# A change to a kernel

A Trainium2 kernel in raw Bass. Each change is traced through the code before it is run; then its result is given, and at the end why.

## The inputs

From the reference program:

~~~python
kernel_name = 'mk_cond_seq_d1_seqx_r4_5a38b0'
_drawn_inputs = setup_inputs
def setup_inputs(seed: int=0):
    np.random.seed(seed)
    _w = jnp.asarray
    def _rec_inputs():
        import jax
        import jax.numpy as jnp
        _rk = jax.random.key(seed)
        x = -0.0003929 + 0.9999 * jax.random.normal(jax.random.fold_in(_rk, 1), (16, 256, 256), jnp.float32)
        _lenS = 256 - jax.random.randint(jax.random.fold_in(_rk, 7), (16,), 0, max(1, 256 // 4) + 1, jnp.int32)
        _lenS2 = 256 - jax.random.randint(jax.random.fold_in(_rk, 8), (16,), 0, max(1, 256 // 4) + 1, jnp.int32)
        cond_256 = -0.0209273 + 1.04763 * jax.random.normal(jax.random.fold_in(_rk, 11), (16, 64), jnp.float32)
        return (x, cond_256)
    x, cond_256 = _rec_inputs()
    def _L0_cond_setup():
        import jax, jax.numpy as jnp
        import numpy as np
        EPS = 1e-06
        def act_quant(x):
            scale = 127.0 / jnp.clip(jnp.max(jnp.abs(x), axis=-1, keepdims=True), 1e-05, None)
            return jnp.clip(jnp.round(x * scale), -128.0, 127.0) / scale
        def weight_quant(w):
            scale = 1.0 / jnp.clip(jnp.mean(jnp.abs(w)), 1e-05, None)
            return jnp.clip(jnp.round(w * scale), -1.0, 1.0) / scale
        key = jax.random.key(seed)
        k0, k1, k2, k3, k4 = jax.random.split(key, 5)
        B, S, D, FF, C = (4, 1024, 256, 1024, 64)
        return {'x': jax.random.normal(k0, (B, S, D), jnp.float32), 'cond': jax.random.normal(k1, (B, C), jnp.float32), 'norm_w': jax.random.normal(k2, (D, C), jnp.float32) * 0.02, 'up_w': jax.random.normal(k3, (2 * FF, D), jnp.float32) * 0.02, 'down_w': jax.random.normal(k4, (D, FF), jnp.float32) * 0.02}
    _L0_cond_all = _L0_cond_setup()
    _L0_cond_in = {k: v for k, v in _L0_cond_all.items() if k in ('norm_w', 'up_w', 'down_w')}
    del _L0_cond_all
    return {'x': x, 'cond_256': cond_256, 'L0_cond_norm_w': _L0_cond_in['norm_w'], 'L0_cond_up_w': _L0_cond_in['up_w'], 'L0_cond_down_w': _L0_cond_in['down_w']}
def setup_inputs(seed=0):
    import zlib
    import numpy as np
    out = dict(_drawn_inputs(seed))
    spreads = {}
    factors = {'cond_256': 8.0, 'L0_cond_norm_w': 8.0}
    for name, (base, spread) in spreads.items():
        noise = np.random.default_rng([zlib.crc32(name.encode()), seed]).standard_normal(out[name].shape)
        drawn = base * np.exp(spread * noise) if base else spread * noise
        out[name] = jnp.asarray(drawn.astype(out[name].dtype))
    for name, factor in factors.items():
        out[name] = (out[name] * factor).astype(out[name].dtype)
    return out
~~~

## The kernel

This version passes the check below.

~~~python
from contextlib import ExitStack
import concourse.bass as bass
from concourse import mybir
P = 128
F32 = mybir.dt.float32
F32R = mybir.dt.float32r
BF16 = mybir.dt.bfloat16
I32 = mybir.dt.int32
ALU = mybir.AluOpType
ACT = mybir.ActivationFunctionType
AX = mybir.AxisListType
EPS = 1e-6
CLIP = 1e-5
QMAX = 127.0
ROUND = 1.5 * 2.0 ** 23
RSQRT_SEED = float(0x5F3759DF)
RSQRT_STEPS = 3
def gated_ffn(nc, x_rows, x_cols, cond_t, norm_t, up_t, down_t, out_rows):
    bodies, _, K, body_tokens = x_cols.shape
    batches, _, per_batch, D = x_rows.shape
    C = cond_t.shape[0]
    UP_BLOCKS, BLOCK = up_t.shape[1], up_t.shape[3]
    HALVES = UP_BLOCKS // 2
    FF = HALVES * BLOCK
    FCH = FF // P
    TILES = body_tokens // P
    ROWS = TILES // per_batch
    TOK = per_batch * P
    assert K * P == D and FCH * P == FF and bodies * ROWS == batches
    with ExitStack() as ctx:
        def sb(name, shape, dt):
            return ctx.enter_context(nc.sbuf_tensor(name, shape, dt))
        def psum(name, shape, dt):
            return ctx.enter_context(nc.psum_tensor(name, shape, dt))
        def sem(name):
            return ctx.enter_context(nc.semaphore(name))
        x_sb = sb("x_sb", [P, batches, per_batch, D], F32)
        xt_sb = sb("xt_sb", [P, bodies, K, body_tokens], F32)
        up_sb = sb("up_sb", [P, UP_BLOCKS, K, BLOCK], F32)
        down_sb = sb("down_sb", [P, FCH, D], F32)
        cond_sb = sb("cond_sb", [C, batches], F32)
        norm_sb = sb("norm_sb", [C, K, P], F32)
        up_hi = sb("up_hi", [P, UP_BLOCKS, K, BLOCK], F32R)
        up_lo = sb("up_lo", [P, UP_BLOCKS, K, BLOCK], F32R)
        xs_hi = sb("xs_hi", [P, ROWS, K, TOK], F32R)
        xs_lo = sb("xs_lo", [P, ROWS, K, TOK], F32R)
        down_round = sb("down_round", [P, FCH, D], F32)
        down_abs = sb("down_abs", [P, FCH, D], F32)
        down_q = sb("down_q", [P, FCH, D], BF16)
        h_q = sb("h_q", [P, 2, FCH, P], BF16)
        gelu = sb("gelu", [P, HALVES, BLOCK], F32)
        h = sb("h", [P, 2, FF + 1], F32)
        h_round = sb("h_round", [P, 2, FF], F32)
        h_int = sb("h_int", [P, 2, FF], BF16)
        scale_sb = sb("scale_sb", [P, K, batches], F32)
        ones = sb("ones", [P, P], F32)
        round_bias = sb("round_bias", [P, 1], F32)
        square = sb("square", [P, TILES, D], F32)
        sumsq = sb("sumsq", [P, TILES], F32)
        ms = sb("ms", [P, TILES], F32)
        rs = sb("rs", [P, TILES], F32)
        rs_quant = sb("rs_quant", [P, TILES], F32)
        rs_next = sb("rs_next", [P, TILES], F32)
        newton = sb("newton", [P, TILES], F32)
        absmax = sb("absmax", [P, 1], F32)
        rowmax = sb("rowmax", [P, 2], F32)
        inverse = sb("inverse", [P, 1], F32)
        quant = sb("quant", [P, 2], F32)
        dequant = sb("dequant", [P, 2], F32)
        down_sum = sb("down_sum", [P, 1], F32)
        down_mean = sb("down_mean", [P, 1], F32)
        down_scale = sb("down_scale", [P, 1], F32)
        down_factor = sb("down_factor", [P, 1], F32)
        gate_ps = [psum(f"gate_ps{c}", [P, BLOCK], F32) for c in range(HALVES)]
        val_ps = [psum(f"val_ps{c}", [P, BLOCK], F32) for c in range(HALVES)]
        setup_ps = psum("setup_ps", [P, 512], F32)
        y_ps = [psum(f"y_ps{n}", [P, 512], F32) for n in range(2)]
        cond_loaded = sem("cond_loaded")
        up_loaded = [sem(f"up_loaded{n}") for n in range(UP_BLOCKS)]
        down_loaded = sem("down_loaded")
        xt_first_loaded = sem("xt_first_loaded")
        xt_loaded = sem("xt_loaded")
        x_loaded = sem("x_loaded")
        stored = sem("stored")
        sp_passed = sem("sp_passed")
        pool_passed = sem("pool_passed")
        ones_ready = sem("ones_ready")
        bias_ready = sem("bias_ready")
        scale_ps_ready = sem("scale_ps_ready")
        scale_ready = sem("scale_ready")
        up_hi_ready = sem("up_hi_ready")
        up_lo_ready = sem("up_lo_ready")
        down_sum_ready = sem("down_sum_ready")
        down_sum_ps_ready = sem("down_sum_ps_ready")
        down_step = sem("down_step")
        down_scale_ready = sem("down_scale_ready")
        down_round_ready = sem("down_round_ready")
        down_q_ready = sem("down_q_ready")
        sumsq_ready = sem("sumsq_ready")
        newton_step = sem("newton_step")
        ms_ready = sem("ms_ready")
        rs_ready = sem("rs_ready")
        xs_hi_ready = sem("xs_hi_ready")
        xs_ready = sem("xs_ready")
        gate_ready = sem("gate_ready")
        val_ready = sem("val_ready")
        gelu_ready = sem("gelu_ready")
        h_ready = sem("h_ready")
        absmax_ready = sem("absmax_ready")
        rowmax_ready = sem("rowmax_ready")
        inverse_ready = sem("inverse_ready")
        quant_ready = sem("quant_ready")
        dequant_ready = sem("dequant_ready")
        round_ready = sem("round_ready")
        h_int_ready = sem("h_int_ready")
        turned = [sem(f"turned{n}") for n in range(2)]
        y_ready = sem("y_ready")
        y_done = sem("y_done")
        block = ctx.enter_context(nc.Block())
        def wait_alone(engine, semaphore, value, passed):
            engine.wait_ge(semaphore, value)
            engine.sem_inc(passed, 1)
        def of_slot(i, j):
            return i * (TILES // 2) + j // 2
        def before(i, j):
            return (i, j - 1) if j >= 1 else (i - 1, j - 1 + TILES)
        def two_before(i, j):
            return before(*before(i, j))
        @block.sync
        def _(sp):
            def load_body(i):
                sp.wait_ge(xt_loaded, 16 * i)
                sp.wait_ge(x_loaded, 16 * i)
                sp.dma_start(xt_sb[:, bass.ds(i, 1), :, :].rearrange("p o k t -> p (o k t)"),
                             x_cols[bass.ds(i, 1)].rearrange("o p k t -> p (o k t)"))\
                    .then_inc(xt_loaded, 16)
                sp.dma_start(x_sb[:, bass.ds(i * ROWS, ROWS), :, :],
                             x_rows[bass.ds(i * ROWS, ROWS)].rearrange("b p j d -> p b j d"))\
                    .then_inc(x_loaded, 16)
            def store_row(b):
                sp.wait_ge(y_done, (b + 1) * per_batch)
                sp.dma_start(out_rows[bass.ds(b, 1)].rearrange("o p j d -> (o p) (j d)"),
                             x_sb[:, bass.ds(b, 1), :, :].rearrange("p o j d -> p (o j d)")).then_inc(stored, 16)
            def turn(t, slot, reused):
                if reused:
                    wait_alone(sp, y_ready, t - 1, sp_passed)
                wait_alone(sp, h_int_ready, t + 1, sp_passed)
                sp.dma_start_transpose(h_q[:, slot, :, :], h_int[:, slot, :]).then_inc(turned[slot], 16)
            def body(i, first, load):
                if load:
                    load_body(i + 2)
                for j in range(TILES):
                    turn(i * TILES + j, j % 2, not (first and j < 2))
                    if j % per_batch == 1 and not (first and j == 1):
                        store_row(i * ROWS + j // per_batch - 1)
            sp.dma_start(cond_sb[:, :], cond_t).then_inc(cond_loaded, 16)
            sp.dma_start(norm_sb[:, :, :], norm_t).then_inc(cond_loaded, 16)
            sp.dma_start(xt_sb[:, 0, :, 0:TOK], x_cols[0, :, :, 0:TOK]).then_inc(xt_first_loaded, 16)
            sp.dma_start(up_sb[:, 0, :, :], up_t[:, 0, :, :]).then_inc(up_loaded[0], 16)
            sp.dma_start(x_sb[:, 0:ROWS, :, :], x_rows[0:ROWS].rearrange("b p j d -> p b j d"))\
                .then_inc(x_loaded, 16)
            for n in range(1, UP_BLOCKS):
                sp.dma_start(up_sb[:, n, :, :], up_t[:, n, :, :]).then_inc(up_loaded[n], 16)
            sp.dma_start(down_sb[:, :, :], down_t).then_inc(down_loaded, 16)
            sp.dma_start(xt_sb[:, 0, :, TOK:body_tokens], x_cols[0, :, :, TOK:body_tokens]).then_inc(xt_loaded, 16)
            load_body(1)
            body(0, True, True)
            with sp.Fori(1, bodies - 2) as i:
                body(i, False, True)
            body(bodies - 2, False, False)
            body(bodies - 1, False, False)
            store_row(batches - 1)
            sp.wait_ge(stored, 16 * batches)
        @block.gpsimd
        def _(pool):
            def rsqrt(i):
                v, y = ms[:, :], rs_next[:, :]
                steps = 1 + 4 * RSQRT_STEPS
                pool_wait(sumsq_ready, (i + 1) * TILES)
                nc.gpsimd.tensor_scalar(v, sumsq[:, :], 1.0 / D, EPS, ALU.mult, ALU.add).then_inc(ms_ready, 1)
                pool_wait(ms_ready, i + 1)
                nc.gpsimd.tensor_scalar(y.bitcast(I32), v.bitcast(I32), -0.5, RSQRT_SEED, ALU.mult, ALU.add)\
                    .then_inc(newton_step, 1)
                for n in range(RSQRT_STEPS):
                    at = i * steps + 4 * n
                    pool_wait(newton_step, at + 1)
                    nc.gpsimd.tensor_tensor(newton[:, :], y, y, ALU.mult).then_inc(newton_step, 1)
                    pool_wait(newton_step, at + 2)
                    nc.gpsimd.tensor_tensor(newton[:, :], newton[:, :], v, ALU.mult).then_inc(newton_step, 1)
                    pool_wait(newton_step, at + 3)
                    nc.gpsimd.tensor_scalar(newton[:, :], newton[:, :], -0.5, 1.5, ALU.mult, ALU.add)\
                        .then_inc(newton_step, 1)
                    pool_wait(newton_step, at + 4)
                    nc.gpsimd.tensor_tensor(y, newton[:, :], y, ALU.mult).then_inc(newton_step, 1)
                pool_wait(newton_step, (i + 1) * steps)
            def use_rs(tiles):
                nc.gpsimd.tensor_scalar(rs_quant[:, tiles], rs_next[:, tiles], QMAX, None, ALU.mult)\
                    .then_inc(rs_ready, 1)
                nc.gpsimd.tensor_copy(rs[:, tiles], rs_next[:, tiles]).then_inc(rs_ready, 1)
            def pool_wait(semaphore, value):
                wait_alone(pool, semaphore, value, pool_passed)
            nc.gpsimd.memset(ones[:, :], 1.0).then_inc(ones_ready, 1)
            nc.gpsimd.memset(round_bias[:, :], ROUND).then_inc(bias_ready, 1)
            rsqrt(0)
            use_rs(slice(0, TILES - 1))
            use_rs(slice(TILES - 1, TILES))
            pool.wait_ge(down_loaded, 16)
            pool.wait_ge(down_scale_ready, 1)
            nc.gpsimd.tensor_scalar(down_round[:, :, :], down_sb[:, :, :], down_scale[:, :], ROUND,
                                    ALU.mult, ALU.add).then_inc(down_round_ready, 1)
            pool.wait_ge(down_round_ready, 1)
            nc.gpsimd.tensor_scalar(down_round[:, :, :], down_round[:, :, :], ROUND + 1.0, ROUND - 1.0,
                                    ALU.min, ALU.max).then_inc(down_round_ready, 1)
            pool.wait_ge(down_round_ready, 2)
            nc.gpsimd.tensor_scalar(down_q[:, :, :], down_round[:, :, :], 1.0, -ROUND, ALU.mult, ALU.add)\
                .then_inc(down_q_ready, 1)
            with pool.Fori(1, bodies) as i:
                rsqrt(i)
                pool_wait(quant_ready, i * TILES - 1)
                use_rs(slice(0, TILES - 1))
                pool_wait(quant_ready, i * TILES)
                use_rs(slice(TILES - 1, TILES))
        @block.tensor
        def _(pe):
            def parts(b_slot, j):
                tokens = slice((j % per_batch) * P, (j % per_batch + 1) * P)
                for k in range(K):
                    yield k, xs_hi[:, b_slot, k, tokens], up_hi
                    yield k, xs_hi[:, b_slot, k, tokens], up_lo
                    yield k, xs_lo[:, b_slot, k, tokens], up_hi
            def up_product(out, j, n, done):
                every = list(parts(j // per_batch, j))
                for m, (k, x_part, up_part) in enumerate(every):
                    mm = nc.tensor.matmul(out[:, :], x_part, up_part[:, n, k, :],
                                          start=(m == 0), stop=(m == len(every) - 1))
                mm.then_inc(done, 1)
            def gate_half(i, j, c, first):
                t = i * TILES + j
                if first and j == 0:
                    pe.wait_ge(up_hi_ready, 2 * c + 1)
                    pe.wait_ge(up_lo_ready, 2 * c + 1)
                else:
                    pe.wait_ge(gelu_ready, HALVES * (t - 1) + c + 1)
                up_product(gate_ps[c], j, 2 * c, gate_ready)
            def val_half(i, j, c, first):
                t = i * TILES + j
                if first and j == 0:
                    pe.wait_ge(up_hi_ready, 2 * c + 2)
                    pe.wait_ge(up_lo_ready, 2 * c + 2)
                else:
                    pe.wait_ge(h_ready, HALVES * (t - 1) + c + 1)
                up_product(val_ps[c], j, 2 * c + 1, val_ready)
            def down_product(i, j, reused):
                t, slot = i * TILES + j, j % 2
                pe.wait_ge(turned[slot], 16 * (of_slot(i, j) + 1))
                if reused:
                    pe.wait_ge(y_done, t - 1)
                for n in range(FCH):
                    mm = nc.tensor.matmul(y_ps[slot][:, 0:D], h_q[:, slot, n, :], down_q[:, n, :],
                                          start=(n == 0), stop=(n == FCH - 1))
                mm.then_inc(y_ready, 1)
            def body(i, first):
                for j in range(TILES):
                    t = i * TILES + j
                    if j % per_batch == 0:
                        pe.wait_ge(xs_ready, i * ROWS + j // per_batch + 1)
                    gate_half(i, j, 0, first)
                    if first and j == 1:
                        pe.wait_ge(ones_ready, 1)
                        pe.wait_ge(down_sum_ready, 1)
                        nc.tensor.matmul(setup_ps[:, 0:1], ones[:, :], down_sum[:, :], start=True, stop=True)\
                            .then_inc(down_sum_ps_ready, 1)
                    val_half(i, j, 0, first)
                    if not (first and j < 2):
                        if first and j == 2:
                            pe.wait_ge(down_q_ready, 1)
                        down_product(*two_before(i, j), not (first and j < 4))
                    gate_half(i, j, 1, first)
                    val_half(i, j, 1, first)
            pe.wait_ge(cond_loaded, 32)
            for k in range(K):
                mm = nc.tensor.matmul(setup_ps[:, k * batches:(k + 1) * batches], norm_sb[:, k, :], cond_sb[:, :],
                                      start=True, stop=True)
            mm.then_inc(scale_ps_ready, 1)
            body(0, True)
            with pe.Fori(1, bodies) as i:
                body(i, False)
            down_product(bodies - 1, TILES - 2, True)
            down_product(bodies - 1, TILES - 1, True)
        @block.scalar
        def _(act):
            def sum_of_squares(i, j):
                row = x_sb[:, bass.ds(i * ROWS + j // per_batch, 1), j % per_batch, :]\
                    .rearrange("p o d -> p (o d)")
                nc.scalar.activation(square[:, j, :], row, ACT.Square,
                                     accum_out=sumsq[:, j:j + 1]).then_inc(sumsq_ready, 1)
            def gelu_half(i, j, c, first):
                t = i * TILES + j
                act.wait_ge(gate_ready, HALVES * t + c + 1)
                if c == 0 and j in (0, TILES - 1):
                    act.wait_ge(rs_ready, 4 * i + (2 if j == 0 else 4))
                if not (first and j == 0):
                    act.wait_ge(h_ready, HALVES * (t - 1) + c + 1)
                nc.scalar.activation(gelu[:, c, :], gate_ps[c][:, :], ACT.Gelu,
                                     scale=rs[:, j:j + 1]).then_inc(gelu_ready, 1)
            def round_rows(t, slot, reused):
                act.wait_ge(quant_ready, t + 1)
                if reused:
                    act.wait_ge(h_int_ready, t - 1)
                nc.scalar.activation(h_round[:, slot, :], h[:, slot, 0:FF], ACT.Identity,
                                     scale=quant[:, slot:slot + 1], bias=round_bias[:, :])\
                    .then_inc(round_ready, 1)
            def body(i, first, last):
                for j in range(TILES):
                    t = i * TILES + j
                    if j == 0 and not last:
                        act.wait_ge(x_loaded, 16 * (i + 2))
                        act.wait_ge(ms_ready, i + 1)
                    gelu_half(i, j, 0, first)
                    if first and j == 0:
                        act.wait_ge(down_loaded, 16)
                        nc.scalar.activation(down_abs[:, :, :], down_sb[:, :, :], ACT.Abs,
                                             accum_out=down_sum[:, :]).then_inc(down_sum_ready, 1)
                    if not (first and j == 0):
                        round_rows(t - 1, (j - 1) % 2, not (first and j < 3))
                    if j < TILES // 2 and not last:
                        sum_of_squares(i + 1, 2 * j)
                        sum_of_squares(i + 1, 2 * j + 1)
                    gelu_half(i, j, 1, first)
            for n in range(UP_BLOCKS):
                act.wait_ge(up_loaded[n], 16)
                nc.scalar.activation(up_hi[:, n, :, :], up_sb[:, n, :, :], ACT.Copy).then_inc(up_hi_ready, 1)
                if n == 0:
                    act.wait_ge(x_loaded, 16)
                    for j in range(TILES):
                        sum_of_squares(0, j)
            act.wait_ge(bias_ready, 1)
            body(0, True, False)
            with act.Fori(1, bodies - 1) as i:
                body(i, False, False)
            body(bodies - 1, False, True)
            last = bodies * TILES - 1
            round_rows(last, last % 2, True)
        @block.vector
        def _(dve):
            def scaled_parts(i, row, reused):
                b = i * ROWS + row
                if reused:
                    dve.wait_ge(xt_loaded, 16 * (i + 1))
                if reused:
                    dve.wait_ge(val_ready, (b - ROWS + 1) * per_batch * HALVES)
                tokens = slice(row * TOK, (row + 1) * TOK)
                for k in range(K):
                    xt = xt_sb[:, bass.ds(i, 1), k, tokens].rearrange("p o t -> p (o t)")
                    nc.vector.tensor_scalar(xs_hi[:, row, k, :], xt, scale_sb[:, k, bass.ds(b, 1)], None, ALU.mult)\
                        .then_inc(xs_hi_ready, 1)
                for k in range(K):
                    xt = xt_sb[:, bass.ds(i, 1), k, tokens].rearrange("p o t -> p (o t)")
                    dve.wait_ge(xs_hi_ready, b * K + k + 1)
                    ins = nc.vector.scalar_tensor_tensor(xs_lo[:, row, k, :], xt, scale_sb[:, k, bass.ds(b, 1)],
                                                         xs_hi[:, row, k, :].bitcast(F32), ALU.mult, ALU.subtract)
                ins.then_inc(xs_ready, 1)
            def h_half(i, j, c, first):
                t = i * TILES + j
                slot = j % 2
                columns = slice(c * BLOCK, (c + 1) * BLOCK)
                dve.wait_ge(val_ready, HALVES * t + c + 1)
                dve.wait_ge(gelu_ready, HALVES * t + c + 1)
                if c == 0 and not (first and j < 2):
                    dve.wait_ge(round_ready, t - 1)
                nc.vector.tensor_tensor(h[:, slot, columns], val_ps[c][:, :], gelu[:, c, :], ALU.mult)\
                    .then_inc(h_ready, 1)
                dve.wait_ge(h_ready, HALVES * t + c + 1)
                if c == 0:
                    nc.vector.tensor_reduce(h[:, slot, FF:FF + 1], h[:, slot, columns], AX.X, ALU.max,
                                            apply_absolute_value=True).then_inc(absmax_ready, 1)
                else:
                    dve.wait_ge(absmax_ready, HALVES * t + 1)
                    nc.vector.tensor_reduce(absmax[:, :], h[:, slot, BLOCK:FF + 1], AX.X, ALU.max,
                                            apply_absolute_value=True).then_inc(absmax_ready, 1)
            def row_factors(i, j):
                t = i * TILES + j
                slot = j % 2
                dve.wait_ge(absmax_ready, HALVES * (t + 1))
                nc.vector.tensor_scalar(rowmax[:, slot:slot + 1], absmax[:, :], rs[:, j:j + 1], CLIP, ALU.mult, ALU.max)\
                    .then_inc(rowmax_ready, 1)
                if j in (0, TILES - 1):
                    dve.wait_ge(rs_ready, 4 * i + (2 if j == 0 else 4))
                dve.wait_ge(rowmax_ready, t + 1)
                nc.vector.reciprocal(inverse[:, :], rowmax[:, slot:slot + 1]).then_inc(inverse_ready, 1)
                dve.wait_ge(inverse_ready, t + 1)
                nc.vector.tensor_tensor(quant[:, slot:slot + 1], rs_quant[:, j:j + 1], inverse[:, :], ALU.mult)\
                    .then_inc(quant_ready, 1)
            def row_results(t, slot):
                nc.vector.tensor_scalar(dequant[:, slot:slot + 1], rowmax[:, slot:slot + 1], down_factor[:, :],
                                        None, ALU.mult).then_inc(dequant_ready, 1)
            def integers(i, j, reused):
                t, slot = i * TILES + j, j % 2
                dve.wait_ge(round_ready, t + 1)
                if reused:
                    dve.wait_ge(turned[slot], 16 * of_slot(i, j))
                nc.vector.tensor_scalar(h_int[:, slot, :], h_round[:, slot, :], -ROUND, None, ALU.add)\
                    .then_inc(h_int_ready, 1)
            def result(i, j):
                t = i * TILES + j
                row = x_sb[:, bass.ds(i * ROWS + j // per_batch, 1), j % per_batch, :]\
                    .rearrange("p o d -> p (o d)")
                dve.wait_ge(y_ready, t + 1)
                dve.wait_ge(dequant_ready, t + 1)
                nc.vector.scalar_tensor_tensor(row, y_ps[j % 2][:, 0:D], dequant[:, j % 2:j % 2 + 1], row,
                                               ALU.mult, ALU.add).then_inc(y_done, 1)
            def body(i, first, last):
                for j in range(TILES):
                    t = i * TILES + j
                    h_half(i, j, 0, first)
                    if not (first and j == 0):
                        integers(*before(i, j), not (first and j < 3))
                        row_results(t - 1, (j - 1) % 2)
                    if not (first and j < 2):
                        result(*two_before(i, j))
                    if j == 0:
                        if first:
                            dve.wait_ge(xt_loaded, 16)
                        scaled_parts(i, 1, not first)
                    if j == per_batch and not last:
                        scaled_parts(i + 1, 0, True)
                    h_half(i, j, 1, first)
                    row_factors(i, j)
                    if first and j == 0:
                        down_weights_scale()
            def down_weights_scale():
                dve.wait_ge(down_sum_ps_ready, 1)
                nc.vector.tensor_scalar(down_mean[:, :], setup_ps[:, 0:1], 1.0 / (FF * D), CLIP, ALU.mult, ALU.max)\
                    .then_inc(down_step, 1)
                dve.wait_ge(down_step, 1)
                nc.vector.reciprocal(down_scale[:, :], down_mean[:, :]).then_inc(down_scale_ready, 1)
                nc.vector.tensor_scalar(down_factor[:, :], down_mean[:, :], 1.0 / QMAX, None, ALU.mult)\
                    .then_inc(down_step, 1)
                dve.wait_ge(down_step, 2)
            dve.wait_ge(scale_ps_ready, 1)
            nc.vector.tensor_scalar(scale_sb[:, :, :].rearrange("p k b -> p (k b)"), setup_ps[:, 0:K * batches],
                                    1.0, None, ALU.add).then_inc(scale_ready, 1)
            dve.wait_ge(scale_ready, 1)
            dve.wait_ge(xt_first_loaded, 16)
            scaled_parts(0, 0, False)
            for n in range(UP_BLOCKS):
                dve.wait_ge(up_hi_ready, n + 1)
                nc.vector.tensor_tensor(up_lo[:, n, :, :], up_sb[:, n, :, :], up_hi[:, n, :, :].bitcast(F32),
                                        ALU.subtract).then_inc(up_lo_ready, 1)
            body(0, True, False)
            with dve.Fori(1, bodies - 1) as i:
                body(i, False, False)
            body(bodies - 1, False, True)
            last = bodies * TILES - 1
            integers(bodies - 1, TILES - 1, True)
            row_results(last, last % 2)
            result(bodies - 1, TILES - 2)
            result(bodies - 1, TILES - 1)
def kernel(x, cond_256, L0_cond_norm_w, L0_cond_up_w, L0_cond_down_w):
    import numpy as np
    import concourse.bacc as bacc
    from concourse.bass_utils import run_bass_kernel_spmd
    x, cond, norm_w, up_w, down_w = (np.asarray(a) for a in (x, cond_256, L0_cond_norm_w, L0_cond_up_w,
                                                             L0_cond_down_w))
    batches, seq, d = x.shape
    ff = down_w.shape[1]
    per_batch, k, half, body_rows = seq // P, d // P, ff // 2, 2
    x_rows = x.reshape(batches, P, per_batch, d)
    x_cols = x_rows.reshape(batches // body_rows, body_rows, P, per_batch, k, P).transpose(0, 5, 4, 1, 3, 2)
    x_cols = x_cols.reshape(batches // body_rows, P, k, body_rows * seq)
    up_t = up_w.reshape(2, 2, half, k, P)[::-1].transpose(4, 1, 0, 3, 2).reshape(P, 4, k, half)
    down_t = down_w.reshape(d, ff // P, P).transpose(2, 1, 0)
    norm_t = norm_w.reshape(k, P, -1).transpose(2, 0, 1)
    arrays = {"x_rows": x_rows, "x_cols": x_cols, "cond_t": cond.T, "norm_t": norm_t, "up_t": up_t,
              "down_t": down_t}
    arrays = {name: np.ascontiguousarray(a) for name, a in arrays.items()}
    nc = bacc.Bacc("TRN2", target_bir_lowering=False, num_devices=1)
    args = [nc.dram_tensor(name, a.shape, mybir.dt.from_np(a.dtype), kind="ExternalInput").ap()
            for name, a in arrays.items()]
    out = nc.dram_tensor("y_rows", x_rows.shape, F32, kind="ExternalOutput").ap()
    gated_ffn(nc, *args, out)
    r = run_bass_kernel_spmd(nc, [arrays], core_ids=[0])
    return r.results[0]["y_rows"].reshape(batches, seq, d)
~~~

## The check

Each version is built for the chip and then run in the instruction-level simulator with its race detector on. The run must end, and the outputs must be finite and agree with the reference within bounds. A version can fail by a data race, a semaphore race, a deadlock, NaN or inf, wrong values, a read of memory that it has not written, or a refusal by the build. The simulator fills memory that was never written with NaN and refuses most reads of bytes that still belong to an earlier tile. The race detector takes semaphore waits and drains, with what follows from them, as order. Queue order serves between TensorE's matmuls and transposes, except in the row-tile case below; on another engine it does not order a compute instruction's write after an earlier compute instruction's read, whatever the distance. It also counts as data races, when nothing orders them, two engines on one PSUM bank and 32-partition quadrant, reads included; two matmuls from different row tiles of one tiling mode into one bank and quadrant; and two Pool instructions in which different Q7 cores both read or both write the same 16 partitions, the cores being counted from each operand's start partition. A wait on an engine's compute instruction covers its earlier compute instructions. Most reads of SBUF or PSUM bytes last written under another tensor's name are refused, padding included.

## Change 1, to the kernel above

~~~diff
--- before.py
+++ after.py
@@ -95,6 +95,7 @@
         down_step = sem("down_step")
         down_scale_ready = sem("down_scale_ready")
         down_round_ready = sem("down_round_ready")
+        down_clip_ready = sem("down_clip_ready")
         down_q_ready = sem("down_q_ready")
         sumsq_ready = sem("sumsq_ready")
         newton_step = sem("newton_step")
@@ -131,12 +132,12 @@
             def load_body(i):
                 sp.wait_ge(xt_loaded, 16 * i)
                 sp.wait_ge(x_loaded, 16 * i)
+                sp.dma_start(x_sb[:, bass.ds(i * ROWS, ROWS), :, :],
+                             x_rows[bass.ds(i * ROWS, ROWS)].rearrange("b p j d -> p b j d"))\
+                    .then_inc(x_loaded, 16)
                 sp.dma_start(xt_sb[:, bass.ds(i, 1), :, :].rearrange("p o k t -> p (o k t)"),
                              x_cols[bass.ds(i, 1)].rearrange("o p k t -> p (o k t)"))\
                     .then_inc(xt_loaded, 16)
-                sp.dma_start(x_sb[:, bass.ds(i * ROWS, ROWS), :, :],
-                             x_rows[bass.ds(i * ROWS, ROWS)].rearrange("b p j d -> p b j d"))\
-                    .then_inc(x_loaded, 16)
             def store_row(b):
                 sp.wait_ge(y_done, (b + 1) * per_batch)
                 sp.dma_start(out_rows[bass.ds(b, 1)].rearrange("o p j d -> (o p) (j d)"),
@@ -161,8 +162,8 @@
                 .then_inc(x_loaded, 16)
             for n in range(1, UP_BLOCKS):
                 sp.dma_start(up_sb[:, n, :, :], up_t[:, n, :, :]).then_inc(up_loaded[n], 16)
+            sp.dma_start(xt_sb[:, 0, :, TOK:body_tokens], x_cols[0, :, :, TOK:body_tokens]).then_inc(xt_loaded, 16)
             sp.dma_start(down_sb[:, :, :], down_t).then_inc(down_loaded, 16)
-            sp.dma_start(xt_sb[:, 0, :, TOK:body_tokens], x_cols[0, :, :, TOK:body_tokens]).then_inc(xt_loaded, 16)
             load_body(1)
             body(0, True, True)
             with sp.Fori(1, bodies - 2) as i:
@@ -208,10 +209,7 @@
             pool.wait_ge(down_scale_ready, 1)
             nc.gpsimd.tensor_scalar(down_round[:, :, :], down_sb[:, :, :], down_scale[:, :], ROUND,
                                     ALU.mult, ALU.add).then_inc(down_round_ready, 1)
-            pool.wait_ge(down_round_ready, 1)
-            nc.gpsimd.tensor_scalar(down_round[:, :, :], down_round[:, :, :], ROUND + 1.0, ROUND - 1.0,
-                                    ALU.min, ALU.max).then_inc(down_round_ready, 1)
-            pool.wait_ge(down_round_ready, 2)
+            pool.wait_ge(down_clip_ready, 1)
             nc.gpsimd.tensor_scalar(down_q[:, :, :], down_round[:, :, :], 1.0, -ROUND, ALU.mult, ALU.add)\
                 .then_inc(down_q_ready, 1)
             with pool.Fori(1, bodies) as i:
@@ -271,11 +269,11 @@
                         nc.tensor.matmul(setup_ps[:, 0:1], ones[:, :], down_sum[:, :], start=True, stop=True)\
                             .then_inc(down_sum_ps_ready, 1)
                     val_half(i, j, 0, first)
+                    gate_half(i, j, 1, first)
                     if not (first and j < 2):
                         if first and j == 2:
                             pe.wait_ge(down_q_ready, 1)
                         down_product(*two_before(i, j), not (first and j < 4))
-                    gate_half(i, j, 1, first)
                     val_half(i, j, 1, first)
             pe.wait_ge(cond_loaded, 32)
             for k in range(K):
@@ -313,7 +311,7 @@
             def body(i, first, last):
                 for j in range(TILES):
                     t = i * TILES + j
-                    if j == 0 and not last:
+                    if j == 1 and not last:
                         act.wait_ge(x_loaded, 16 * (i + 2))
                         act.wait_ge(ms_ready, i + 1)
                     gelu_half(i, j, 0, first)
@@ -323,10 +321,12 @@
                                              accum_out=down_sum[:, :]).then_inc(down_sum_ready, 1)
                     if not (first and j == 0):
                         round_rows(t - 1, (j - 1) % 2, not (first and j < 3))
-                    if j < TILES // 2 and not last:
-                        sum_of_squares(i + 1, 2 * j)
-                        sum_of_squares(i + 1, 2 * j + 1)
+                    if j in (1, 2) and not last:
+                        sum_of_squares(i + 1, 2 * j - 2)
+                        sum_of_squares(i + 1, 2 * j - 1)
                     gelu_half(i, j, 1, first)
+            act.wait_ge(bias_ready, 1)
+            nc.scalar.activation(gelu[:, 0, 0:1], round_bias[:, :], ACT.Gelu)
             for n in range(UP_BLOCKS):
                 act.wait_ge(up_loaded[n], 16)
                 nc.scalar.activation(up_hi[:, n, :, :], up_sb[:, n, :, :], ACT.Copy).then_inc(up_hi_ready, 1)
@@ -334,7 +334,6 @@
                     act.wait_ge(x_loaded, 16)
                     for j in range(TILES):
                         sum_of_squares(0, j)
-            act.wait_ge(bias_ready, 1)
             body(0, True, False)
             with act.Fori(1, bodies - 1) as i:
                 body(i, False, False)
@@ -416,8 +415,6 @@
                     if not (first and j == 0):
                         integers(*before(i, j), not (first and j < 3))
                         row_results(t - 1, (j - 1) % 2)
-                    if not (first and j < 2):
-                        result(*two_before(i, j))
                     if j == 0:
                         if first:
                             dve.wait_ge(xt_loaded, 16)
@@ -426,8 +423,14 @@
                         scaled_parts(i + 1, 0, True)
                     h_half(i, j, 1, first)
                     row_factors(i, j)
+                    if not (first and j < 2):
+                        result(*two_before(i, j))
                     if first and j == 0:
                         down_weights_scale()
+                    if first and j == 1:
+                        dve.wait_ge(down_round_ready, 1)
+                        nc.vector.tensor_scalar(down_round[:, :, :], down_round[:, :, :], ROUND + 1.0, ROUND - 1.0,
+                                                ALU.min, ALU.max).then_inc(down_clip_ready, 1)
             def down_weights_scale():
                 dve.wait_ge(down_sum_ps_ready, 1)
                 nc.vector.tensor_scalar(down_mean[:, :], setup_ps[:, 0:1], 1.0 / (FF * D), CLIP, ALU.mult, ALU.max)\
@@ -453,6 +456,7 @@
             body(bodies - 1, False, True)
             last = bodies * TILES - 1
             integers(bodies - 1, TILES - 1, True)
+            dve.wait_ge(y_done, last - 1)
             row_results(last, last % 2)
             result(bodies - 1, TILES - 2)
             result(bodies - 1, TILES - 1)
~~~

### Trace

1. Hunks in order.
 - New semaphore `down_clip_ready`.
 - `load_body`: the x load is issued before the xt load; semaphores `x_loaded`, `xt_loaded`.
 - SP prologue: the rest of `xt_sb` slot 0 is issued before `down_sb`.
 - Pool: the clip of `down_round` and its two waits go; a wait on `down_clip_ready` comes.
 - PE: `gate_half(i, j, 1)` runs before `down_product`; banks `gate_ps1`, `y_ps`.
 - ACT: the `x_loaded`/`ms_ready` waits move from j=0 to j=1; sums of squares move from j=0,1 to j=1,2.
 - ACT: a Gelu of `round_bias` into `gelu[:, 0, 0:1]` comes early; the `bias_ready` wait moves up with it.
 - DVE: `result` goes after `row_factors`; the clip comes at first j=1; the tail gets a `y_done` wait.

2. Numbers: batches 16, per_batch 2, D 256, K 2, ROWS 2, bodies 8, TILES 4, FF 1024, BLOCK 512, HALVES 2, FCH 8, tiles t=0..31. No buffer grows. PSUM stays at 2+2+1+2 = 7 of 8 banks. One more semaphore leaves the count under the 256 on the core, of which some are reserved.

3. Loads. Can the swap blur a semaphore count? `load_body(i)` waits `xt_loaded >= 16*i` and `x_loaded >= 16*i` before either start, so each semaphore has one DMA in flight. For i=1: the initial x load gives `x_loaded` 16, and the `TOK:body_tokens` piece gives `xt_loaded` 16. For i=9 there is no call, since SP's loop ends at i=5 (load 7) and the last two bodies load nothing. The full 16 is waited each time, which the Trainium skill's DMA page requires for landed data. `down_loaded` has its own semaphore and precedes `load_body(1)`, whose waits concern only issued DMAs. Order among the DMAs is not relied on.

4. ACT's x wait. Body i, j=1 waits `x_loaded >= 16*(i+2)`, covering load i+1. Body 0 wants 32, from `load_body(1)` in the prologue. Body 3 wants 80, from `load_body(4)` issued at SP body 2. Body 6 wants 128, from `load_body(7)` at SP body 5. No j=0 sum remains ahead of the wait: `j in (1, 2)` gives tiles 0,1 (2j-2, 2j-1 at j=1) and 2,3 (j=2), each once. `sumsq_ready` rises by 4 per body, as `(i + 1) * TILES` on Pool expects.

5. Is overwriting `sumsq` safe? Pool's read for body i ends in `ms_ready` i+1, and ACT waits for it at j=1 before the first new sum. The later read of those x rows by DVE `result(i+1, ...)` follows ACT's `gelu_half` of body i+1 through h, round, h_int, turned, y_ready. That chain also carries the x load to DVE and puts ACT's reads before the in-place write.

6. Can the later sums starve Pool? `rsqrt(i+1)` needs them after ACT j=2 of body i. ACT needs `rs_ready` 4(i+1)+2 only in body i+1, and Pool gives it after `quant_ready` 4(i+1)-1, i.e. tile 4i+2's quant. DVE's tile 4i+2 needs nothing of the new rs. No cycle.

7. The early Gelu. Its input is `[P,1]` float32, memset by Pool and covered by `act.wait_ge(bias_ready, 1)`. Output is finite, about 1.26e7. It has no increment; what orders the later write by `gelu_half(0, 0, 0)` to the same bytes? ACT's copy of block 0 increments `up_hi_ready` after the dummy, and a wait on it covers earlier ACT instructions. PE waits `up_hi_ready >= 1`, then increments `gate_ready`, and ACT waits for `gate_ready >= 1` before the real Gelu. The path is complete. DVE reads `gelu` only after `gelu_ready` 1. The later uses of `round_bias` remain behind the early wait.

8. PE order. `gate_half(i,j,1)` waits `gelu_ready >= 2(t-1)+2`, and ACT's half-1 Gelu of tile t-1 has read `gate_ps1` by then. Does ACT need the delayed down product for that? That Gelu needs `gate_ready` 2t and `h_ready` 2(t-2)+2, i.e. h half 1 of t-2. It follows `round_rows(t-2)`, which needs `quant_ready` t-1, so DVE iteration t-2. In that iteration `result(t-4)` needs only `down_product(t-4)`, PE iteration t-2. All older work.
 `down_product(t-2)` wants `turned` for t-2 and, if reused, `y_done >= t-3`. At t=4: `y_done >= 1`, from `result(0)` at the end of DVE iteration 2. At t=31: 28, from `result(27)` in iteration 29. Before PE's `val_half(31, c=1)`, DVE can finish iteration 30, so it is reachable.

9. SP against the later `result`. After turn t (odd), `store_row` waits `y_done >= t-1`, i.e. results to t-2, done at the end of DVE iteration t. Turn t itself needs `h_int_ready` t+1, from iteration t+1. So the store wait is already reachable. Turn t's `y_ready >= t-1` needs `down_product(t-2)`, PE iteration t: reachable.

10. Does moved `result` lose protection of `dequant`? `result(t-2)` reads `dequant[t%2]` at the end of iteration t; `row_results(t)` overwrites it in iteration t+1. Queue order on DVE does not serve here. Between them `h_half(t+1, c=0)` issues its multiply and waits `h_ready >= 2(t+1)+1`, DVE's own later instruction, which covers `result(t-2)`. Closed for t=2..30.
 At the tail no `h_half` follows: `result(29)` reads `dequant[1]` and `row_results(31)` writes `dequant[1]`. The added `dve.wait_ge(y_done, last - 1)` waits for 30; results 0..29 give exactly 30. Closed, and not a hang.
 `result(30)` then waits `dequant_ready >= 31` and `y_ready >= 31`, from the PE tail.

11. `y_ps`: before writing slot t%2, PE waits `y_done >= t-1`, which includes `result(t-2)`, the last reader. `result(30)` and `down_product(31)` use different banks.

12. Other DVE temporaries. `rowmax[(t-1)%2]` is read by `row_results(t-1)` in iteration t; it is rewritten in iteration t+1, with `h_ready` waits between. `absmax` and `inverse` have the same own-engine waits before reuse. `xs_hi` reuse rests on `val_ready`: at body i, j=2 it needs 8i+4, tile 4i+1's last val product, which already precedes DVE's j=2. PE still issues that val last of the tile's x readers.

13. The clip on DVE. Pool writes `down_round` and increments `down_round_ready`; DVE waits for 1, clips in place with immediates ROUND+1 and ROUND-1 (exact float32), and increments `down_clip_ready`; Pool waits for it and writes `down_q`. Every edge crosses by semaphore, and float32 SBUF on DVE is legal. Input and output coincide exactly, so a 2-port mode does not shift the halves over each other.
 Cycle? At the end of iteration 1 DVE waits for Pool, which needs `down_loaded` and `down_scale_ready`, given by DVE at the end of iteration 0. That in turn needs PE's j=1 setup matmul, after `gelu_ready` 1 and `down_sum_ready`, both from ACT's j=0. PE's `down_q_ready` wait is at j=2. Pool's body-1 work comes after `down_q`, and ACT asks for it only in body 1. No cycle.
 `down_round_ready` now ends at 1 and nobody waits for 2.

14. Values: the clip, the squares and the result have unchanged arithmetic. Forecast: no fault found. The riskiest access is the tail overwrite of `dequant[1]`, closed by `dve.wait_ge(y_done, last - 1)`; next is the unsignalled Gelu write, closed through `up_hi_ready` and `gate_ready`. The version should pass.

Verdict before the run: it passes the check (chance of passing: 93 in 100).

### Result

The version passed the check.

## Why change 1 passed

A near version failed with a data race:

~~~text
RaceCondition: Single-core race (core 0)
WRITE(dequant) without proper synchronization with prior op READ(dequant) which is DVE instruction #389, but this WRITE is only synchronized with DVE instructions through #388.
[cut]
~~~

From that version to this one:

~~~diff
--- before.py
+++ after.py
@@ -457,4 +457,5 @@
             last = bodies * TILES - 1
             integers(bodies - 1, TILES - 1, True)
+            dve.wait_ge(y_done, last - 1)
             row_results(last, last % 2)
             result(bodies - 1, TILES - 2)
~~~

The weakest place is DVE's tail. `result(29)` ends the last iteration, j=3 of body 7, and reads `dequant[:, 1:2]` as its scalar. After it, `row_results(31, 1)` writes the same column.

Within the loop, the next `h_half` waits on its own `h_ready`, which covers the earlier `result`. No `h_half` follows iteration 31. `integers` waits for `round_ready` 32, which ACT gives after `quant_ready` 32. That increment comes from the quant multiply in `row_factors`, issued just before `result(29)`, so the order stops one instruction short. `turned` does not reach further.

This matches the near version's message: the write is synchronised through #388 but not with the read in #389. Likely #388 is that multiply and #389 is `result(29)`; the message names neither tile.

The line `dve.wait_ge(y_done, last - 1)` waits for 31 - 1 = 30. Results 0 to 29 give exactly 30, so it covers the read and can be met before `result(30)`.

The deciding rule comes from the stated check and the message: DVE queue order does not order a write after an earlier read. The Trainium skill's VectorE page measures only stale reads after writes on one engine, so harm on a chip from this write after a read is not run.

The trace in hindsight. The forecast was right. Step 10 decided it: it found that "At the tail no `h_half` follows", named `result(29)` and `row_results(31)` on `dequant[1]`, and counted 30 increments against a wait for 30. The near version's message bears this out. The pass settles, for the checker, the doubts about the early Gelu write in step 7, the waits of PE and SP on the later `result` in steps 8 and 9, and the Pool to DVE to Pool clip in step 13. No step rested on left-out lines or on a guess.

To carry over. When an instruction that reads a rotating buffer moves to the end of a loop body on DVE, find the wait that covered it before the next write of that slot, and check the code after the loop separately, where the next trip's waits are missing.
